# A change to a kernel

A Trainium2 kernel in raw Bass. Each change is traced through the code before it is run; then its result is given, and at the end why.

## The inputs

From the reference program:

~~~python
kernel_name = 'mk_seq_preln_d4_jaxref_r8_07a5ff'
~~~

The reference program's inputs, by name, type and shape:

~~~text
L0_attn_x: float32 [16, 256, 128]
L0_attn_Wqkv: float32 [384, 128]
L0_attn_Wproj: float32 [128, 128]
L0_attn_bproj: float32 [128]
L0_ffn_w_gate: int32 [384, 128]
L0_ffn_w_up: int32 [384, 128]
L0_ffn_w_down: int32 [128, 384]
L1_attn_Wqkv: float32 [128, 384]
L1_attn_bqkv: float32 [384]
L1_attn_Wout: float32 [128, 128]
L1_attn_bout: float32 [128]
L1_ffn_router_w: float32 [16, 128]
L1_ffn_correction_bias: float32 [16]
L1_ffn_gate_w: float32 [16, 128, 32]
L1_ffn_up_w: float32 [16, 128, 32]
L1_ffn_down_w: float32 [16, 32, 128]
L1_ffn_shared_gate_w: float32 [256, 128]
L1_ffn_shared_up_w: float32 [256, 128]
L1_ffn_shared_down_w: float32 [128, 256]
L2_attn_in_proj_w: float32 [128, 128]
L2_attn_conv_w: float32 [128, 1, 4]
L2_attn_conv_b: float32 [128]
L2_attn_W_q: float32 [128, 128]
L2_attn_W_k: float32 [128, 128]
L2_attn_W_v: float32 [128, 128]
L2_attn_W_alpha: float32 [128, 128]
L2_attn_b_alpha: float32 [128]
L2_attn_W_beta: float32 [128, 128]
L2_attn_b_beta: float32 [128]
L2_attn_out_proj_w: float32 [128, 128]
L2_ffn_W1: float32 [512, 128]
L2_ffn_b1: float32 [512]
L2_ffn_W2: float32 [128, 512]
L2_ffn_b2: float32 [128]
L3_attn_Wr: float32 [128, 2]
L3_attn_br: float32 [2]
L3_attn_step_bias: float32 [3]
L3_attn_ln1_g: float32 [128]
L3_attn_ln1_b: float32 [128]
L3_attn_ln2_g: float32 [128]
L3_attn_ln2_b: float32 [128]
L3_attn_ls1: float32 [128]
L3_attn_ls2: float32 [128]
L3_attn_Wqkv: float32 [128, 384]
L3_attn_Wout: float32 [128, 128]
L3_attn_Wgate: float32 [128, 128]
L3_attn_Win_ssm: float32 [128, 256]
L3_attn_conv_w: float32 [128, 1, 4]
L3_attn_conv_b: float32 [128]
L3_attn_Wout_ssm: float32 [128, 128]
L3_attn_Wg: float32 [128, 8]
L3_attn_W1: float32 [8, 128, 256]
L3_attn_W2: float32 [8, 256, 128]
L3_attn_W3: float32 [8, 128, 256]
L3_ffn_router_kernel_DE: float32 [128, 8]
L3_ffn_kernel_gating_EDF: float32 [8, 128, 256]
L3_ffn_kernel_up_EDF: float32 [8, 128, 256]
L3_ffn_kernel_down_EFD: float32 [8, 256, 128]
~~~

## The kernel

This version passes the check below. Parts that the changes do not touch are left out, as marked.

~~~python
from contextlib import ExitStack
import numpy as np
import concourse.bass as bass
from concourse import mybir
F32 = mybir.dt.float32
F32R = mybir.dt.float32r
BF16 = mybir.dt.bfloat16
I32 = mybir.dt.int32
ALU = mybir.AluOpType
ACT = mybir.ActivationFunctionType
AX = mybir.AxisListType
P = 128
BATCH, T, C = 16, 256, 128
# ... lines 14 to 16 left out
H, HD = 16, 8
# ... lines 18 to 39 left out
        self.sem, self.per, self.base = sem, per, base
    def at(self, it, k=None):
        return self.base + it * self.per + (self.per if k is None else k)
# ... lines 43 to 59 left out
        self.ps = ctx.enter_context(nc.psum_tensor("ps", [P, 8, 512], F32))
        self.X = self.sb("X", [P, TILES, C])
        self.XT = self.sb("XT", [P, TILES * P])
# ... lines 63 to 70 left out
        at = 4096
# ... lines 72 to 86 left out
        self.logits = self.sb("logits", [P, TILES, 16])
# ... lines 88 to 94 left out
    def sb(self, name, shape, dt=F32):
# ... lines 96 to 109 left out
        at, views = 0, {}
# ... lines 111 to 116 left out
        out, at = [], 0
# ... lines 118 to 145 left out
class Norm:
    def __init__(self, k, tiles, bank, router=None, tail_t=None, scale=None, shift=None, src=None):
        self.k, self.J, self.bank, self.router, self.tail_t = k, tiles, bank, router, tail_t
# ... lines 149 to 164 left out
    def normalise(self, dve, it):
        k = self.k
        dve.wait_ge(self.e["rstd_ready"].sem, self.e["rstd_ready"].at(it))
        if begun(it):
            dve.wait_ge(self.e["turned"].sem, self.e["turned"].at(it - 1))
# ... lines 170 to 183 left out
    def pool_keep(self, pool, it):
        k = self.k
        pool.wait_ge(self.e["xt_ready"].sem, self.e["xt_ready"].at(it))
        k.step(pool)
        pool.tensor_copy(k.XT[:, bass.ts(it, self.J * P)], self.tail_t).then_inc(self.e["kept"].sem, 1)
# ... lines 189 to 192 left out
    def pe(self, pe, it):
        k = self.k
        pe.wait_ge(self.e["xn_ready"].sem, self.e["xn_ready"].at(it))
        if begun(it):
            pe.wait_ge(self.e["xt_ready"].sem, self.e["xt_ready"].at(it - 1))
        for j in range(self.J):
            ins = pe.transpose(k.ps[:, self.bank, j * P:(j + 1) * P], k.xn[:, j, :], k.w["const"]["ident"])
        ins.then_inc(self.e["turned"].sem, 1)
    def pe_route(self, pe, it):
        k = self.k
        pe.wait_ge(self.e["xt_ready"].sem, self.e["xt_ready"].at(it))
        if begun(it):
            pe.wait_ge(self.e["logits_read"].sem, self.e["logits_read"].at(it - 1))
        n = self.router.shape[1]
        for j in range(self.J):
            ins = pe.matmul(k.ps[:, self.bank, j * n:(j + 1) * n], self.tail_t[:, j * P:(j + 1) * P], self.router,
                            start=True, stop=True)
        ins.then_inc(self.e["logits_ready"].sem, 1)
    def act(self, act, it):
        k = self.k
        act.wait_ge(self.e["turned"].sem, self.e["turned"].at(it))
        src = k.ps[:, self.bank, 0:self.J * P]
        if self.router is not None:
            if begun(it):
                act.wait_ge(self.e["kept"].sem, self.e["kept"].at(it - 1))
            if begun(it):
                act.wait_ge(self.e["logits_ready"].sem, self.e["logits_ready"].at(it - 1))
# ... lines 220 to 222 left out
        if self.scale is None:
            act.activation(dst, src, ACT.Copy).then_inc(self.e["xt_ready"].sem, 1)
        else:
            act.activation(dst, src, ACT.Identity, bias=self.shift, scale=self.scale).then_inc(self.e["xt_ready"].sem, 1)
    def act_route(self, act, it):
        k = self.k
        n = self.router.shape[1]
        act.wait_ge(self.e["logits_ready"].sem, self.e["logits_ready"].at(it))
        for j in range(self.J):
            ins = act.activation(k.logits[:, it * self.J + j, 0:n], k.ps[:, self.bank, j * n:(j + 1) * n], ACT.Copy)
        ins.then_inc(self.e["logits_read"].sem, 1)
def phase_setup(k):
    nc = k.nc
    ln = Norm(k, 4, 0)
    def sp(sp):
        for name in ("const", "l0"):
            sp.dma_start(k.wload[name], k.dram[name]).then_inc(k.arrive[name], 16)
        sp.dma_start(k.X[:, :, :], k.dram["x"]).then_inc(k.arrive["x"], 16)
# ... lines 241 to 265 left out
def phase_linear_attention(k):
    nc, ps, w, cst = k.nc, k.ps, k.w["l0"], k.w["const"]
    e = k.signals(NBLK, xs_ready=1, q_ready=1, kv_ready=1, neg_ready=2, exp_ready=2, phi_ready=1, v_ready=1,
                  prod_ready=1, bd_ready=1, out_ready=1, norm_ready=1, proj_ready=1, proj_read=1)
    ln = Norm(k, 4, 7)
# ... lines 271 to 277 left out
    def pool(pool):
        pool.memset(vb[:, :, 128:129], 1.0)
        def body(it, late):
# ... lines 281 to 283 left out
            pool.tensor_copy(xs, k.XT[:, bass.ts(it, BLK)]).then_inc(e["xs_ready"].sem, 1)
            late()
        over_late(pool, NBLK, body, lambda it: ln.pool(pool, it))
    def pe(pe):
        pe.wait_ge(k.arrive["l0"], 16)
        def body(it, late):
            if begun(it):
                pe.wait_ge(e["phi_ready"].sem, e["phi_ready"].at(it - 1))
            pe.matmul(ps[:, 0, :], w["wq"], k.XT[:, bass.ts(it, BLK)], start=True, stop=True).then_inc(e["q_ready"].sem, 1)
# ... lines 293 to 299 left out
            pe.wait_ge(e["v_ready"].sem, e["v_ready"].at(it))
# ... lines 301 to 307 left out
        def late(it, stage):
# ... lines 309 to 316 left out
            if stage == 1:
                pe.wait_ge(e["norm_ready"].sem, e["norm_ready"].at(it))
                if begun(it):
                    pe.wait_ge(e["proj_read"].sem, e["proj_read"].at(it - 1))
# ... lines 321 to 326 left out
    def act(act):
        def body(it, late):
# ... lines 329 to 335 left out
            act.activation(vb[:, :, 0:128].rearrange("p (b t) c -> p b t c", b=2), kpart(128),
                           ACT.Copy).then_inc(e["v_ready"].sem, 1)
            late()
        over_late(act, NBLK, body, lambda it: ln.act(act, it))
    def dve(dve):
# ... lines 341 to 363 left out
        def late(it, stage):
# ... lines 365 to 373 left out
            if stage == 1:
                dve.wait_ge(e["proj_ready"].sem, e["proj_ready"].at(it))
                dve.tensor_tensor(tmp, ps[:, 6, :].rearrange("p (j c) -> p j c", c=P),
                                  w["bproj"].rearrange("p (a c) -> p a c", a=1).broadcast_to([P, 4, P]),
                                  ALU.add).then_inc(e["proj_read"].sem, 1)
# ... lines 379 to 387 left out
def phase_ffn(k, w, chunks, per_y, func=ACT.Silu, b1=None, comb_t=None, routed=0, comb=None, finish=None, ln=None,
              pre=None, store=None):
    nc, ps = k.nc, k.ps
# ... lines 391 to 397 left out
    read, normed, turned, routes = (1, 4, 6, 8) if outs > 1 else (-1, 1, 2, 4)
# ... lines 399 to 454 left out
    def act(act):
# ... lines 456 to 480 left out
        def late(it, stage):
            if ln and stage == 0:
                ln.act(act, it)
            if ln and stage == 1 and ln.router is not None:
                ln.act_route(act, it)
# ... lines 486 to 546 left out
def row4(ap, n=4):
    return ap.rearrange("p (a c) -> p a c", a=1).broadcast_to([P, n, ap.shape[1]])
def pick_first_max(dve, v, code, work, picked):
    top, eq = work
    n, m = v.shape[1], v.shape[2]
    dve.tensor_reduce(top[:, 0:n], v, AX.X, ALU.max)
# ... lines 553 to 557 left out
    dve.tensor_reduce(top[:, n:2 * n], eq, AX.X, ALU.max)
# ... lines 559 to 565 left out
def spread_last(ap, m):
    return ap.rearrange("p (n a) -> p n a", a=1).broadcast_to([P, ap.shape[1], m])
def phase_route_groups(k, comb_t):
    nc, ps, cst, w = k.nc, k.ps, k.w["const"], k.w["l1f"]
    e = k.signals(1, bounded=1, score_exp=1, combined=1)
    t = k.signals(NBLK, staged=1, comb_turned=1, comb_kept=1)
    expn, score, sb, eq, picked, sel, top, gs, g1, g2, geq, stage = k.carve(
        (32, 16), (32, 16), (32, 16), (32, 16), (32, 16), (32, 16), (256,), (32, 4), (32, 4), (32, 4), (32, 4), (4, 16))
    def act(act):
        act.wait_ge(e["bounded"].sem, e["bounded"].at(0))
        act.activation(expn, expn, ACT.Exp, scale=-1.0).then_inc(e["score_exp"].sem, 1)
        def body(it):
            act.wait_ge(t["comb_turned"].sem, t["comb_turned"].at(it))
            act.activation(comb_t[0:16, bass.ts(it, BLK)], ps[0:16, 0, :], ACT.Copy).then_inc(t["comb_kept"].sem, 1)
        over(act, NBLK, body)
    def pe(pe):
        pe.wait_ge(e["combined"].sem, e["combined"].at(0))
        def body(it):
# ... lines 584 to 586 left out
            for j in range(4):
                ins = pe.transpose(ps[0:16, 0, j * P:(j + 1) * P], stage[:, j, :], cst["ident"])
# ... lines 589 to 598 left out
    def dve(dve):
        dve.wait_ge(k.arrive["l1f"], 16)
        dve.tensor_scalar(expn, k.logits[:, :, :], EXP_MIN, None, ALU.max).then_inc(e["bounded"].sem, 1)
# ... lines 602 to 609 left out
        dve.tensor_copy(sel, sb)
        dve.tensor_reduce(gs.rearrange("p n g -> p (n g)"), four(sb), AX.X, ALU.max)
        dve.drain()
        pick_first_max(dve, four(sel), cst["code4"], (top, four(eq)), four(picked))
        dve.tensor_reduce(g1.rearrange("p n g -> p (n g)"), four(sel), AX.X, ALU.max)
# ... lines 615 to 617 left out
        pick_first_max(dve, gs, cst["code4"], (top, geq), g1)
        pick_first_max(dve, gs, cst["code4"], (top, geq), g2)
# ... lines 620 to 624 left out
        dve.memset(sel, 0.0)
        dve.drain()
        for _ in range(4):
            pick_first_max(dve, sb, cst["code16"], (top, eq), picked)
            dve.tensor_tensor(sel, sel, picked, ALU.add)
            dve.drain()
        dve.tensor_tensor(sel, sel, score, ALU.mult)
        dve.drain()
        dve.tensor_reduce(top[:, 0:TILES], sel, AX.X, ALU.add)
# ... lines 634 to 638 left out
        dve.tensor_tensor(k.combine[:, :, :], sel, spread_last(top[:, TILES:2 * TILES], 16),
                          ALU.mult).then_inc(e["combined"].sem, 1)
    k.add_phase(pe=pe, act=act, dve=dve, pool=pool)
def phase_route_two(k, renormalise):
    cst = k.w["const"]
    e = k.signals(1, shifted=1, prob_exp=1)
    v, p, eq, picked, sel, top, pair = k.carve((32, 8), (32, 8), (32, 8), (32, 8), (32, 8), (128,), (2, 32))
    code8 = cst["code16"][:, 8:16]
# ... lines 647 to 654 left out
    def dve(dve):
        dve.tensor_reduce(top[:, 0:TILES], k.logits[:, :, 0:8], AX.X, ALU.max)
        dve.drain()
        dve.tensor_tensor(v, k.logits[:, :, 0:8], spread_last(top[:, 0:TILES], 8),
                          ALU.subtract).then_inc(e["shifted"].sem, 1)
        dve.wait_ge(e["prob_exp"].sem, e["prob_exp"].at(0))
        dve.tensor_reduce(top[:, 0:TILES], v, AX.X, ALU.add)
# ... lines 662 to 667 left out
        if soft:
            dve.tensor_reduce(pair[:, 0, :], p, AX.X, ALU.max)
        dve.drain()
        pick_first_max(dve, v, code8, (top, eq), sel)
        if soft:
            dve.tensor_reduce(pair[:, 1, :], v, AX.X, ALU.max)
# ... lines 674 to 676 left out
        if soft:
# ... lines 678 to 684 left out
            dve.tensor_tensor(sel, sel, spread_last(pair[:, 1, :], 8), ALU.mult)
            dve.tensor_tensor(picked, picked, spread_last(pair[:, 0, :], 8), ALU.mult)
            dve.drain()
            dve.tensor_tensor(k.combine[:, :, 0:8], sel, picked, ALU.add)
        else:
            dve.tensor_tensor(sel, sel, picked, ALU.add)
            dve.drain()
            dve.tensor_tensor(sel, sel, p, ALU.mult)
            dve.drain()
            dve.tensor_reduce(top[:, 0:TILES], sel, AX.X, ALU.add)
# ... lines 695 to 699 left out
            dve.tensor_tensor(k.combine[:, :, 0:8], sel, spread_last(top[:, TILES:2 * TILES], 8), ALU.mult)
# ... lines 701 to 707 left out
def phase_attention(k, name, w, biased, causal, finish, ln):
    nc, ps, cst = k.nc, k.ps, k.w["const"]
    e = k.signals(BATCH, qk_ready=1, qk_high=2, qk_split=2, nat_ready=8, max_ready=8, comb_ready=2, mt_turned=2,
                  mt_kept=2, st_ready=8, prob_ready=8, pv_done=4, v_ready=1, v_kept=1, o_kept=1, o_turned=1,
                  heads_ready=1, heads_turned=1, heads_kept=1, proj_ready=1, proj_read=1)
    spread = k.signals(BATCH // 2, qk_even_front=128, qk_even_back=128, qk_odd_front=128, qk_odd_back=128)
    prep = k.signals(1, bias_here=512, wout_here=256)
    PT, on, oT, tmp = k.carve((2, 4, 512), (2, 128), (256,), (2, 128), base=k.scr)
    Vp, ob = k.carve((2, 8, 96), (512,), base=k.scr2[:, 6144:8704])
    wqk, wo, rd = k.carve((2, 128), (128,), (4, 8), base=k.scr2[:, 8960:9728])
    nf, bqk = k.carve((2, 2, 8), (2,), base=k.small[:, 0:64])
    vh = Vp.rearrange("p b a (h c) -> p b a h c", h=2)
    qa, ka, split, mt, comb, sel = k.carve((2, 4, 256), (2, 4, 256), (2, 4, 256), (2, 256), (2, 2, 4, 32), (2, 2, 128),
                                           base=k.scr_r)
    i100, mnat = k.mpack[:, 0:128], k.mpack[:, 128:640]
    steps = [(b, s) for b in range(-2, BATCH + 1) for s in range(8)]
    def has(c):
        return 0 <= c < BATCH
    def here(c, half):
        return spread["qk_" + ("even", "odd")[c % 2] + ("_front", "_back")[half]]
# ... lines 728 to 731 left out
    def sp(sp):
        sp.wait_ge(k.arrive[name], 16)
        for n, src in enumerate(("bq", "bk")):
            for r in range(4):
                for g in range(4):
                    at = 64 * (g // 2) + 16 * r + g % 2
                    if biased:
# ... lines 739 to 743 left out
        for c in range(BATCH):
            for half in range(2):
                if half == 0:
                    sp.wait_ge(e["qk_split"].sem, e["qk_split"].at(c))
                if has(c - 2):
                    sp.wait_ge(e["st_ready"].sem, e["st_ready"].at(c - 2, 4 * half + 4))
                sig = here(c, half)
                for n, dst, parts in ((0, qa, (0, 0, 1, 1)), (1, ka, (2, 3, 2, 3))):
                    for slot in range(4):
                        sp.dma_start(dst[slot:P:4, c % 2, 2 * half:2 * half + 2, :].bitcast(F32),
                                     split[64 * half:64 * half + 64, c % 2, parts[slot], :].bitcast(F32)).then_inc(sig.sem, 16)
    def pool(pool):
        pool.wait_ge(k.arrive[name], 16)
        pool.memset(Vp, 0.0)
# ... lines 758 to 761 left out
        for n, src in enumerate(("wq", "wk")):
            four = w[src].rearrange("p (r h g s d) -> p h r d g s", r=4, h=2, g=2, s=4)
            for half in range(2):
                pool.tensor_scalar(wqk[:, n, 64 * half:64 * half + 64].rearrange("p (r d g) -> p r d g", r=4, g=2),
                                   four[:, half, :, :, :, 0], float(HD) ** -0.5 if n == 0 else 1.0, None, ALU.mult)
        pool.drain()
        for par in range(2):
            for at in (0, 32):
                pool.memset(vh[:, par, :, :, at + HD:at + 2 * HD], 1.0)
        if biased:
            pool.wait_ge(prep["bias_here"].sem, prep["bias_here"].at(0))
            pool.tensor_scalar(bqk[:, 0:1], bqk[:, 0:1], float(HD) ** -0.5, None, ALU.mult)
# ... lines 774 to 776 left out
        def combined(c, half):
            pool.wait_ge(e["max_ready"].sem, e["max_ready"].at(c, 4 * half + 4))
            if has(c - 1):
                pool.wait_ge(e["mt_turned"].sem, e["mt_turned"].at(c - 1, half + 1))
            k.step(pool)
            four = nf[:, half].rearrange("p q (a c) -> p q a c", a=1).broadcast_to([P, 2, 4, 8])
            pool.tensor_copy(comb[:, half, :, :, 0:8], four)
            pool.drain()
            pool.tensor_tensor(comb[:, half, :, :, 8:16], four, comb[:, half, :, :, 0:8].bitcast(F32),
                               ALU.subtract).then_inc(e["comb_ready"].sem, 1)
        for b in range(-1, BATCH + 1):
            if has(b):
                combined(b, 1)
            if has(b - 1):
                ln.pool_rstd(pool, b - 1)
            if has(b + 1):
                combined(b + 1, 0)
            if has(b - 1):
                ln.pool_keep(pool, b - 1)
    def pe(pe):
        pe.wait_ge(k.ready[name], 1)
        pe.wait_ge(k.ready[name + "_sel"], 1)
        pe.wait_ge(prep["wout_here"].sem, prep["wout_here"].at(0))
        pe.wait_ge(k.arrive["mask"], 16)
        pe.wait_ge(k.arrive["l1f"], 16)
        def turned_scores(b, s, turn):
            g, x, half, par = s // 2, s % 2, s // 4, b % 2
            pair = (2 * x, 2 * x + 1)
# ... lines 805 to 832 stand in the diff
            g, x, par = p // 2, p % 2, c % 2
            if turn == 0:
# ... lines 835 to 881 stand in the diff
        def project(c):
            if has(c - 2):
# ... lines 884 to 891 stand in the diff
            ins.then_inc(e["qk_ready"].sem, 1)
        def turn_maxima(c, half):
            pe.wait_ge(e["comb_ready"].sem, e["comb_ready"].at(c, half + 1))
            if half:
# ... lines 896 to 905 stand in the diff
            ins.then_inc(e["mt_turned"].sem, 1)
        def project_out(c):
            pe.wait_ge(e["heads_kept"].sem, e["heads_kept"].at(c))
            for t in range(2):
# ... lines 910 to 928 stand in the diff
                if has(b):
# ... lines 930 to 959 stand in the diff
            g, x = s // 2, s % 2
            act.wait_ge(e["st_ready"].sem, e["st_ready"].at(b, s + 1))
            if g >= 2:
# ... lines 963 to 969 stand in the diff
            if has(c - 2):
                act.wait_ge(here(c, 0).sem, here(c, 0).at(c // 2 - 1))
                act.wait_ge(here(c, 1).sem, here(c, 1).at(c // 2 - 1))
            for n in range(2):
                act.activation(split[:, c % 2, 2 * n, :], ps[:, 7, n * 256:n * 256 + 256], ACT.Identity,
                               bias=bqk[:, n:n + 1]).then_inc(e["qk_high"].sem, 1)
        def keep_maxima(c, half):
            act.wait_ge(e["mt_turned"].sem, e["mt_turned"].at(c, half + 1))
            if has(c - 1):
                act.wait_ge(e["st_ready"].sem, e["st_ready"].at(c - 1, 4 * half + 4))
            act.activation(mt[:, half, :], ps[:, 7, 0:256], ACT.Copy).then_inc(e["mt_kept"].sem, 1)
        def keep_values(c):
            act.wait_ge(e["v_ready"].sem, e["v_ready"].at(c))
            if has(c - 2):
# ... lines 984 to 990 stand in the diff
            if has(c - 1):
                act.wait_ge(e["o_turned"].sem, e["o_turned"].at(c - 1))
            act.activation(ob, ps[:, 6, :], ACT.Copy).then_inc(e["o_kept"].sem, 1)
        def keep_heads(c):
            act.wait_ge(e["heads_turned"].sem, e["heads_turned"].at(c))
# ... lines 996 to 1021 stand in the diff
        code = tmp[:, 0, 0:8]
        for gm in range(2):
            dve.tensor_reduce(code[:, 2 * gm:2 * gm + 1], rows_of(4 * gm), AX.X, ALU.add)
            dve.tensor_reduce(code[:, 2 * gm + 1:2 * gm + 2], rows_of(4 * gm + 8), AX.X, ALU.add)
        dve.tensor_reduce(code[:, 4:5], cst["ident"][:, 16:128:32], AX.X, ALU.add)
        dve.drain()
        for gm in range(2):
            dve.tensor_tensor(code[:, 5 + gm:6 + gm], code[:, 2 * gm:2 * gm + 1], code[:, 2 * gm + 1:2 * gm + 2], ALU.add)
        dve.drain()
        for gm in range(2):
            dve.tensor_copy(sel[:, gm, 0, :], code[:, 5 + gm:6 + gm].broadcast_to([P, P]))
            dve.tensor_scalar(sel[:, gm, 1, :], code[:, 5 + gm:6 + gm].broadcast_to([P, P]), code[:, 4:5], None, ALU.add)
        dve.drain().then_inc(k.ready[name + "_sel"], 1)
        dve.wait_ge(k.ready[name], 1)
        def maxima(c, p):
            half, at = p // 4, 4 * ((p // 2) % 2) + 2 * (p % 2)
            dve.wait_ge(e["nat_ready"].sem, e["nat_ready"].at(c, p + 1))
# ... lines 1039 to 1045 stand in the diff
                dve.wait_ge(here(c, 0).sem, here(c, 0).at(c // 2 - 1))
                dve.wait_ge(here(c, 1).sem, here(c, 1).at(c // 2 - 1))
            dve.wait_ge(e["qk_high"].sem, e["qk_high"].at(c))
            for n in range(2):
                dve.scalar_tensor_tensor(split[:, c % 2, 2 * n + 1, :], ps[:, 7, n * 256:n * 256 + 256], bqk[:, n:n + 1],
                                         split[:, c % 2, 2 * n, :].bitcast(F32), ALU.add,
                                         ALU.subtract).then_inc(e["qk_split"].sem, 1)
        def normalised(c):
# ... lines 1054 to 1060 stand in the diff
                ins = dve.tensor_tensor(on.rearrange("p t (a m d) -> p m t a d", m=2, d=HD)[:, m],
                                        turned[:, 2 * m:2 * m + 2, :, 0, :],
                                        rd[:, 2 * m:2 * m + 2, :].rearrange("p t (a u) -> p t a u", u=1).broadcast_to(
                                            [P, 2, 8, HD]), ALU.mult)
            ins.then_inc(e["heads_ready"].sem, 1)
        for b, s in steps:
            if has(nat_of(b, s)[0]):
# ... lines 1068 to 1076 stand in the diff
            if s == 6 and has(b - 1):
                ln.normalise(dve, b - 1)
    k.add_phase(pool=pool, pe=pe, act=act, dve=dve, sp=sp)
def conv_taps(dve, c, x, cw, cb):
    dve.tensor_scalar(c, x, cw[:, 3:4], cb, ALU.mult, ALU.add)
    for n in range(1, 4):
        dve.drain()
        dve.scalar_tensor_tensor(c[:, :, n:T], x[:, :, 0:T - n], cw[:, 3 - n:4 - n], c[:, :, n:T], ALU.mult, ALU.add)
    dve.drain()
def two(ap):
    return ap.rearrange("p (s t) -> p s t", s=2)
def phase_delta_inputs(k, qkv, alpha, beta):
    nc, ps, w = k.nc, k.ps, k.w["l2a"]
    e = k.signals(NBLK, xp_ready=1, conv_ready=1, conv_gate=1, xc_ready=1, five_ready=1, gates_ready=1,
                  gates_kept=1, squares=1, norms_ready=1, inverse_norms=1, five_read=1)
    c, sg, xc, gz, sq, n2, rn, ab = k.carve(
        (512,), (512,), (512,), (2, 4, 128), (4, 256), (4, 4), (4, 4), (16,))
    def pe(pe):
        pe.wait_ge(k.arrive["l2a"], 16)
        def body(it, late):
            if begun(it):
                pe.wait_ge(e["conv_ready"].sem, e["conv_ready"].at(it - 1))
            pe.matmul(ps[:, 0, :], w["win"], k.XT[:, bass.ts(it, BLK)], start=True,
# ... lines 1100 to 1128 left out
    def dve(dve):
# ... lines 1130 to 1138 left out
        def late(it):
# ... lines 1140 to 1143 left out
            dve.tensor_reduce(n2.rearrange("p a b -> p (a b)"), sq.rearrange("p a (b d) -> p (a b) d", d=64), AX.X, ALU.add)
# ... lines 1145 to 1147 left out
            dve.tensor_reduce(ab, gz.rearrange("p a j (h d) -> p (a j h) d", d=64), AX.X, ALU.add)
# ... lines 1149 to 1168 left out
def phase_decays(k, alpha, la, gam):
    ps, cst = k.ps, k.w["const"]
# ... lines 1171 to 1178 left out
    def pe(pe):
        pe.wait_ge(e["logs"].sem, e["logs"].at(0))
        flat = la.rearrange("p t h -> p (t h)")
        pe.matmul(ps[:, 0, 0:64], cst["upinc"], flat, start=True, stop=True)
        pe.matmul(ps[:, 0, 64:128], cst["gt"], flat, start=True, stop=True).then_inc(e["log_sums"].sem, 1)
    k.add_phase(dve=dve, act=act, pe=pe)
def phase_delta_rule(k, qkv, beta, la, gam):
    nc, ps, cst, w = k.nc, k.ps, k.w["const"], k.w["l2a"]
    LV = 7
    e = k.signals(NBLK, copied=1, values_copied=1, carried_kept=1, qk_turned=1, qk_kept=1, gt_ready=1, ratio_sum=1, ratio_exp=1, ratio_ready=1,
                  tri_ready=1, lx_ready=2 * LV, lx_masked=2 * LV, upd_ready=2 * LV, x_grown=2 * LV, u0_ready=1,
                  u0_kept=1, s_ready=1, s_kept=1, carry_ready=1, rhs_ready=1, u1_ready=1, u1_kept=1, o_ready=1,
                  o_kept=1, o_turned=1, oT_kept=1, proj_ready=1, proj_read=1)
    ln = Norm(k, 4, 7)
    nat, kqT, ratio = k.carve((4, 4, 128), (4, 3, 128), (8, 128))
    s2 = k.scr2
    at = [0]
    def more(*shape):
        n = int(np.prod(shape))
        v = s2[:, at[0]:at[0] + n]
        at[0] += n
        names = "abcd"[:len(shape)]
        if len(shape) == 1:
            return v
        return v.rearrange("p (" + " ".join(names) + ") -> p " + " ".join(names), **dict(zip(names[1:], shape[1:])))
# ... lines 1204 to 1206 left out
    U, S, R, QS, O, oT, kqc = more(4, 128), more(2, 128), more(2, 128), more(2, 128), more(4, 128), more(512,), more(2, 2, 128)
    bv = nat[:, :, 3, :]
    wkt = more(4, 128)
    assert at[0] <= s2.shape[1], at
# ... lines 1211 to 1214 left out
    def pool(pool):
        def body(it, late):
# ... lines 1217 to 1224 left out
            for j in range(4):
# ... lines 1226 to 1228 left out
                for h in range(2):
                    ins = pool.tensor_tensor(slg[:, unit(j, h), :], cst["gt"],
# ... lines 1231 to 1233 left out
            pool.tensor_tensor(ratio, ratio, row4(cst["upinc"], 8), ALU.mult).then_inc(e["ratio_ready"].sem, 1)
# ... lines 1235 to 1251 left out
    def pe(pe):
        def body(it, late):
            pe.wait_ge(e["copied"].sem, e["copied"].at(it))
            for t in range(4):
                for n in range(3):
                    ins = pe.transpose(ps[:, t, n * P:(n + 1) * P], nat[:, t, n, :], cst["ident"])
            ins.then_inc(e["qk_turned"].sem, 1)
            late(0)
            for t in range(4):
                for h in range(2):
                    ins = pe.matmul(ps[:, 4 + h, t * P:(t + 1) * P], slg[:, unit(t, h), :], cst["upinc"],
# ... lines 1263 to 1274 left out
            for l in range(LV):
                for hf in range(2):
                    if l:
                        pe.wait_ge(e["x_grown"].sem, e["x_grown"].at(it, 2 * (l - 1) + hf + 1))
                    for n in range(4):
                        un = 4 * hf + n
                        rhs = Xm[:, un, :] if l else cst["ident"]
                        ins = pe.matmul(ps[:, 3 * hf, n * P:(n + 1) * P], tri[:, un, 0, :], rhs, start=True, stop=True)
                    ins.then_inc(e["lx_ready"].sem, 1)
                for hf in range(2):
                    pe.wait_ge(e["lx_masked"].sem, e["lx_masked"].at(it, 2 * l + hf + 1))
                    for n in range(4):
# ... lines 1287 to 1290 left out
                        ins = pe.matmul(ps[:, 3 * hf + 2, n * P:(n + 1) * P], T1[:, un, :],
                                        XTm[:, un, :] if l else cst["ident"], start=True, stop=True)
# ... lines 1293 to 1298 left out
        def late(it, stage):
            if stage == 0:
                pe.wait_ge(e["values_copied"].sem, e["values_copied"].at(it))
                if begun(it):
                    pe.wait_ge(e["proj_read"].sem, e["proj_read"].at(it - 1))
                for b in range(2):
                    for h in range(2):
                        ins = pe.matmul(ps[:, 6, b * P + 64 * h:b * P + 64 * h + 64], XTm[:, unit(2 * b, h), :],
                                        bv[:, 2 * b, hs(h)], start=True, stop=True)
                ins.then_inc(e["u0_ready"].sem, 1)
            if stage == 1:
                if begun(it):
                    pe.wait_ge(ln.e["xt_ready"].sem, ln.e["xt_ready"].at(it - 1))
# ... lines 1312 to 1315 left out
            if stage == 2:
# ... lines 1317 to 1335 left out
                pe.wait_ge(e["o_kept"].sem, e["o_kept"].at(it))
                for t in range(4):
                    ins = pe.transpose(ps[:, 7, t * P:(t + 1) * P], O[:, t, :], cst["ident"])
                ins.then_inc(e["o_turned"].sem, 1)
# ... lines 1340 to 1347 left out
    def act(act):
        def body(it, late):
# ... lines 1350 to 1354 left out
            act.activation(kqT.rearrange("p t n c -> p t (n c)"), ps[:, 0:4, 0:384], ACT.Copy).then_inc(e["qk_kept"].sem, 1)
# ... lines 1356 to 1362 left out
        def late(it, stage):
            if stage == 0:
                act.wait_ge(e["u0_ready"].sem, e["u0_ready"].at(it))
                act.activation(U.rearrange("p (b c) d -> p c b d", c=2)[:, 0], tiles4(ps[:, 6, 0:256]),
                               ACT.Copy).then_inc(e["u0_kept"].sem, 1)
            if stage == 1:
                act.wait_ge(e["u1_ready"].sem, e["u1_ready"].at(it))
                act.activation(U.rearrange("p (b c) d -> p c b d", c=2)[:, 1], tiles4(ps[:, 7, 0:256]),
                               ACT.Copy).then_inc(e["u1_kept"].sem, 1)
                act.wait_ge(e["o_turned"].sem, e["o_turned"].at(it))
                act.activation(oT, ps[:, 7, :], ACT.Copy).then_inc(e["oT_kept"].sem, 1)
                ln.act(act, it)
        over_staged(act, NBLK, body, late, 2)
    def dve(dve):
        def body(it, late):
# ... lines 1378 to 1388 left out
            for l in range(LV):
                mask = cst["lvl"][:, l * P:(l + 1) * P]
# ... lines 1391 to 1396 left out
                for hf in range(2):
                    us = slice(4 * hf, 4 * hf + 4)
                    dve.wait_ge(e["upd_ready"].sem, e["upd_ready"].at(it, 2 * l + hf + 1))
                    if l == 0:
                        dve.tensor_tensor(Xm[:, us, :], row4(cst["ident"]), T1[:, us, :], ALU.subtract)
                        ins = dve.tensor_tensor(XTm[:, us, :], row4(cst["ident"]), tiles4(ps[:, 3 * hf + 2, :]), ALU.subtract)
# ... lines 1403 to 1412 left out
        def late(it, stage):
            if stage == 0:
                dve.wait_ge(e["s_ready"].sem, e["s_ready"].at(it))
                dve.tensor_tensor(S, tiles4(ps[:, 7, 0:256]), row4(cst["bd64"], 2), ALU.mult).then_inc(e["s_kept"].sem, 1)
# ... lines 1417 to 1424 left out
                dve.tensor_tensor(R, bv.rearrange("p (b c) d -> p c b d", c=2)[:, 1], R, ALU.subtract).then_inc(e["rhs_ready"].sem, 1)
# ... lines 1426 to 1430 left out
                dve.drain().then_inc(e["o_kept"].sem, 1)
            if stage == 1:
# ... lines 1433 to 1435 left out
                dve.drain().then_inc(e["proj_read"].sem, 1)
# ... lines 1437 to 1441 left out
def phase_ternary(k, names):
    ps, cst, w = k.ps, k.w["const"], k.w["l2f"]
# ... lines 1444 to 1473 left out
def phase_mix_inputs(k, xp, ssm, gate, wsum, rest):
    nc, ps, w, cst = k.nc, k.ps, k.w["l3a"], k.w["const"]
# ... lines 1476 to 1479 left out
    def pool(pool):
        def body(it):
# ... lines 1482 to 1484 left out
            pool.tensor_copy(xs, k.XT[:, bass.ts(it, BLK)]).then_inc(e["xs_ready"].sem, 1)
# ... lines 1486 to 1563 left out
def eight_layers(nc, dram):
    with ExitStack() as ctx:
        k = Kernel(nc, ctx, dram)
        region = lambda at, n: k.region[:, at:at + n * TILES].rearrange("p (t c) -> p t c", t=TILES)
        X = k.X
# ... lines 1569 to 1584 left out
        def add_attention(dve, it, y, tmp, e):
            dve.tensor_tensor(tmp, y, row4(k.w["l1a"]["bout"], 2), ALU.add).then_inc(e["proj_read"].sem, 1)
# ... lines 1587 to 1590 left out
        tail_t = k.scr2[:, 8704:8960]
# ... lines 1592 to 1614 left out
        def blend(dve, it, y, tmp, e):
            tl = bass.ts(it, 2)
            dve.tensor_tensor(tmp, y, gate[:, tl, :], ALU.mult).then_inc(e["proj_read"].sem, 1)
# ... lines 1618 to 1653 left out
        def store(e):
            def sp(sp):
                def body(it):
                    sp.wait_ge(e["rows_done"].sem, e["rows_done"].at(it))
                    sp.dma_start(dram["out"][:, bass.ts(it, 4), :], X[:, bass.ts(it, 4), :]).then_inc(k.stored, 16)
# ... lines 1659 to 1681 left out
    ln = Norm(k, 4, 7, scale=w["g1"], shift=w["be1"], src=lambda t: xp[:, t, :])
# ... lines 1683 to 1747 left out
def layout(x):
# ... lines 1749 to 1754 left out
    w["l1a"] = dict(wq=heads_four(qkv[:, 0:128]), wk=heads_four(qkv[:, 128:256]), wv=qkv[:, 256:384],
                    wout=heads_halves(g("L1_attn_Wout")), bq=heads_four_bias(b[0:128]), bk=heads_four_bias(b[128:256]),
                    bv=rows(b[256:384]), bout=rows(g("L1_attn_bout")))
# ... lines 1758 to 1802 left out
~~~

## The check

Each version is built for the chip and then run in the instruction-level simulator with its race detector on. The run must end, and the outputs must be finite and agree with the reference within bounds. A version can fail by a data race, a semaphore race, a deadlock, NaN or inf, wrong values, a read of memory that it has not written, or a refusal by the build. The simulator fills memory that was never written with NaN and refuses most reads of bytes that still belong to an earlier tile.

## Change 1, to the kernel above

~~~diff
--- before.py
+++ after.py
@@ -805,28 +805,28 @@
             if turn == 0:
                 if s % 4 == 0:
                     pe.wait_ge(e["mt_kept"].sem, e["mt_kept"].at(b, half + 1))
-                if s >= 2:
-                    pe.wait_ge(e["prob_ready"].sem, e["prob_ready"].at(b, s - 1))
+                if s:
+                    pe.wait_ge(e["prob_ready"].sem, e["prob_ready"].at(b, s))
                 elif has(b - 1):
-                    pe.wait_ge(e["prob_ready"].sem, e["prob_ready"].at(b - 1, s + 7))
+                    pe.wait_ge(e["prob_ready"].sem, e["prob_ready"].at(b - 1))
             if turn in (1, 2):
                 kt = turn - 1
                 for r in pair:
                     t = slice(32 * r, 32 * r + 32)
-                    pe.matmul(ps[:, 2 + r, kt * 256:kt * 256 + 256], ka[t, par, g, kt * P:kt * P + P], qa[t, par, g, :],
+                    pe.matmul(ps[:, 4 + r % 2, kt * 256:kt * 256 + 256], ka[t, par, g, kt * P:kt * P + P], qa[t, par, g, :],
                               start=(kt == 0), stop=False, skip_group_check=True)
             if turn == 3:
                 for kt in range(2):
                     for r in pair:
                         t = slice(32 * r, 32 * r + 32)
-                        ins = pe.matmul(ps[:, 2 + r, kt * 256:kt * 256 + 256], sel[t, g % 2, kt, :], mt[t, half, :],
+                        ins = pe.matmul(ps[:, 4 + r % 2, kt * 256:kt * 256 + 256], sel[t, g % 2, kt, :], mt[t, half, :],
                                         start=False, stop=not causal, skip_group_check=True)
                 if not causal:
                     ins.then_inc(e["st_ready"].sem, 1)
             if turn == 4 and causal:
                 for r in pair:
                     for kt in range(2):
-                        ins = pe.matmul(ps[:, 2 + r, kt * 384:kt * 384 + P], mnat[:, 0:P], i100,
+                        ins = pe.matmul(ps[:, 4 + r % 2, kt * 384:kt * 384 + P], mnat[:, 0:P], i100,
                                         start=False, stop=True, skip_group_check=True)
                 ins.then_inc(e["st_ready"].sem, 1)
         def scores(c, p, turn):
@@ -835,47 +835,49 @@
                 if p % 4 == 0:
                     sig = here(c, p // 4)
                     pe.wait_ge(sig.sem, sig.at(c // 2))
-                if p:
-                    pe.wait_ge(e["max_ready"].sem, e["max_ready"].at(c, p))
+                if p >= 2:
+                    pe.wait_ge(e["max_ready"].sem, e["max_ready"].at(c, p - 1))
                 elif has(c - 1):
-                    pe.wait_ge(e["max_ready"].sem, e["max_ready"].at(c - 1))
+                    pe.wait_ge(e["max_ready"].sem, e["max_ready"].at(c - 1, p + 7))
             if turn in (1, 2):
                 qt = turn - 1
                 for a in range(2):
                     t = slice(32 * (2 * x + a), 32 * (2 * x + a) + 32)
-                    ins = pe.matmul(ps[:, a, qt * 256:qt * 256 + 256], qa[t, par, g, qt * P:qt * P + P], ka[t, par, g, :],
+                    ins = pe.matmul(ps[:, 2 * x + a, qt * 256:qt * 256 + 256], qa[t, par, g, qt * P:qt * P + P], ka[t, par, g, :],
                                     start=(qt == 0), stop=not causal, skip_group_check=True)
                 if turn == 2 and not causal:
                     ins.then_inc(e["nat_ready"].sem, 1)
             if turn == 4 and causal:
                 for a in range(2):
-                    pe.matmul(ps[:, a, 0:256], i100, mnat[:, 0:256], start=False, stop=True, skip_group_check=True)
-                    ins = pe.matmul(ps[:, a, 384:512], i100, mnat[:, 384:512], start=False, stop=True, skip_group_check=True)
+                    pe.matmul(ps[:, 2 * x + a, 0:256], i100, mnat[:, 0:256], start=False, stop=True, skip_group_check=True)
+                    ins = pe.matmul(ps[:, 2 * x + a, 384:512], i100, mnat[:, 384:512], start=False, stop=True,
+                                    skip_group_check=True)
                 ins.then_inc(e["nat_ready"].sem, 1)
-        def values(c, g):
-            pe.wait_ge(e["prob_ready"].sem, e["prob_ready"].at(c, 2 * g + 2))
-            if g == 0:
-                pe.wait_ge(e["v_kept"].sem, e["v_kept"].at(c))
-                if has(c - 1):
-                    pe.wait_ge(e["heads_ready"].sem, e["heads_ready"].at(c - 1))
+        def values(c, g, kt):
+            if kt == 0:
+                pe.wait_ge(e["prob_ready"].sem, e["prob_ready"].at(c, 2 * g + 2))
+                if g == 0:
+                    pe.wait_ge(e["v_kept"].sem, e["v_kept"].at(c))
+                    if has(c - 1):
+                        pe.wait_ge(e["o_kept"].sem, e["o_kept"].at(c - 1))
             at, col = at_window(g), 256 * (g % 2)
-            for kt in range(2):
-                for r in range(4):
-                    ins = pe.matmul(ps[32 * r:32 * r + 32, 6, col:col + 256], Vp[:, c % 2, 4 * kt + r, at:at + 32],
-                                    PT[:, g % 2, r, kt * 256:kt * 256 + 256], start=(g == 0 and kt == 0),
-                                    stop=(g >= 2 and kt == 1), tile_position=(0, 32 * r), skip_group_check=True)
-            ins.then_inc(e["pv_done"].sem, 1)
+            for r in range(4):
+                ins = pe.matmul(ps[32 * r:32 * r + 32, 6, col:col + 256], Vp[:, c % 2, 4 * kt + r, at:at + 32],
+                                PT[:, g % 2, r, kt * 256:kt * 256 + 256], start=(g == 0 and kt == 0),
+                                stop=(g >= 2 and kt == 1), tile_position=(0, 32 * r), skip_group_check=True)
+            if kt:
+                ins.then_inc(e["pv_done"].sem, 1)
         def turn_values(c):
             pe.wait_ge(e["o_kept"].sem, e["o_kept"].at(c))
-            for n in range(4):
-                ins = pe.transpose(ps[:, 6, n * P:(n + 1) * P], ob[:, n * P:(n + 1) * P], cst["ident"])
-            ins.then_inc(e["o_turned"].sem, 1)
-        def turn_heads(c):
-            pe.wait_ge(e["heads_ready"].sem, e["heads_ready"].at(c))
             if has(c + 1):
                 pe.wait_ge(e["mt_kept"].sem, e["mt_kept"].at(c + 1, 2))
             if has(c - 1):
                 pe.wait_ge(ln.e["logits_read"].sem, ln.e["logits_read"].at(c - 1))
+            for n in range(4):
+                ins = pe.transpose(ps[:, 7, n * P:(n + 1) * P], ob[:, n * P:(n + 1) * P], cst["ident"])
+            ins.then_inc(e["o_turned"].sem, 1)
+        def turn_heads(c):
+            pe.wait_ge(e["heads_ready"].sem, e["heads_ready"].at(c))
             for t in range(2):
                 ins = pe.transpose(ps[:, 7, t * P:(t + 1) * P], on[:, t, :], cst["ident"])
             ins.then_inc(e["heads_turned"].sem, 1)
@@ -884,8 +886,10 @@
                 pe.wait_ge(e["mt_kept"].sem, e["mt_kept"].at(c - 2, 1))
             if has(c - 1):
                 pe.wait_ge(e["qk_split"].sem, e["qk_split"].at(c - 1))
+            if has(c - 2):
+                pe.wait_ge(e["v_kept"].sem, e["v_kept"].at(c - 2))
             if has(c - 4):
-                pe.wait_ge(ln.e["logits_read"].sem, ln.e["logits_read"].at(c - 4))
+                pe.wait_ge(ln.e["xt_ready"].sem, ln.e["xt_ready"].at(c - 4))
             x = k.XT[:, c * 256:c * 256 + 256]
             for n in range(2):
                 ins = pe.matmul(ps[:, 7, n * 256:n * 256 + 256], wqk[:, n, :], x, start=True, stop=True)
@@ -896,10 +900,17 @@
                 if has(c + 2):
                     pe.wait_ge(e["qk_split"].sem, e["qk_split"].at(c + 2))
                 if has(c - 2):
-                    pe.wait_ge(ln.e["logits_read"].sem, ln.e["logits_read"].at(c - 2))
-                pe.wait_ge(e["mt_kept"].sem, e["mt_kept"].at(c, 1))
+                    pe.wait_ge(ln.e["xt_ready"].sem, ln.e["xt_ready"].at(c - 2))
+                pe.wait_ge(e["v_kept"].sem, e["v_kept"].at(c))
             else:
-                pe.wait_ge(e["v_kept"].sem, e["v_kept"].at(c))
+                if has(c - 2):
+                    pe.wait_ge(e["proj_read"].sem, e["proj_read"].at(c - 2))
+                if has(c - 1):
+                    pe.wait_ge(e["mt_kept"].sem, e["mt_kept"].at(c - 1, 2))
+                if has(c - 3):
+                    pe.wait_ge(ln.e["logits_read"].sem, ln.e["logits_read"].at(c - 3))
+                if has(c + 1):
+                    pe.wait_ge(e["qk_split"].sem, e["qk_split"].at(c + 1))
             for qt in range(2):
                 ins = pe.transpose(ps[:, 7, qt * P:qt * P + P],
                                    comb[:, half, qt].rearrange("p a c -> p (a c)").bitcast(F32), cst["ident"])
@@ -910,19 +921,21 @@
                 ins = pe.matmul(ps[:, 7, t * P:(t + 1) * P], oT[:, t * P:(t + 1) * P], wo, start=True, stop=True)
             ins.then_inc(e["proj_ready"].sem, 1)
         def project_values(c):
-            if has(c - 2):
-                pe.wait_ge(e["proj_read"].sem, e["proj_read"].at(c - 2))
+            for t in range(2):
+                out = ps[:, 7, 256 + t * P:256 + (t + 1) * P]
+                ins = pe.matmul(out, k.XT[:, c * 256 + t * P:c * 256 + t * P + P], w["wv"], start=True, stop=not biased)
+                if biased:
+                    ins = pe.matmul(out, cst["upinc"][0:1, :], w["bv"][0:1, :], start=False, stop=True)
+            ins.then_inc(e["v_ready"].sem, 1)
+        def route(c):
+            pe.wait_ge(ln.e["xt_ready"].sem, ln.e["xt_ready"].at(c))
             if has(c - 1):
-                pe.wait_ge(e["mt_kept"].sem, e["mt_kept"].at(c - 1, 2))
-            if has(c + 1):
-                pe.wait_ge(e["qk_split"].sem, e["qk_split"].at(c + 1))
-            for t in range(2):
-                ins = pe.matmul(ps[:, 7, t * P:(t + 1) * P], k.XT[:, c * 256 + t * P:c * 256 + t * P + P], w["wv"],
-                                start=True, stop=not biased)
-                if biased:
-                    ins = pe.matmul(ps[:, 7, t * P:(t + 1) * P], cst["upinc"][0:1, :], w["bv"][0:1, :], start=False,
-                                    stop=True)
-            ins.then_inc(e["v_ready"].sem, 1)
+                pe.wait_ge(ln.e["logits_read"].sem, ln.e["logits_read"].at(c - 1))
+            n = ln.router.shape[1]
+            for j in range(2):
+                ins = pe.matmul(ps[:, 7, 256 + j * n:256 + (j + 1) * n], ln.tail_t[:, j * P:(j + 1) * P], ln.router,
+                                start=True, stop=True)
+            ins.then_inc(ln.e["logits_ready"].sem, 1)
         for b, s in steps:
             c, p = nat_of(b, s)
             for turn in range(5):
@@ -930,30 +943,29 @@
                     turned_scores(b, s, turn)
                 if has(c):
                     scores(c, p, turn)
-            if s == 0 and has(b - 2):
-                ln.pe_route(pe, b - 2)
             if s == 1 and has(b + 2):
                 project(b + 2)
             if s == 2 and has(b):
                 turn_maxima(b, 1)
-            if s == 2 and has(b - 1):
+            if s == 2 and has(b - 2):
+                route(b - 2)
+            if s == 3 and has(b - 1):
                 turn_values(b - 1)
-            if s == 3 and has(b - 1):
+            if s == 4 and has(b - 1):
                 turn_heads(b - 1)
-            if s == 4 and has(b - 1):
+            if s == 5 and has(b - 1):
                 project_out(b - 1)
-            if s == 5 and has(b + 1):
-                project_values(b + 1)
             if s == 6 and has(b + 1):
                 turn_maxima(b + 1, 0)
+                project_values(b + 1)
             if s == 7 and has(b - 1):
                 if has(b + 1):
-                    pe.wait_ge(e["mt_kept"].sem, e["mt_kept"].at(b + 1, 1))
+                    pe.wait_ge(e["v_kept"].sem, e["v_kept"].at(b + 1))
                 pe.wait_ge(e["proj_read"].sem, e["proj_read"].at(b - 1))
                 ln.pe(pe, b - 1)
-            if s % 2 and has(b if s > 1 else b - 1):
-                values(*((b, s // 2 - 1) if s > 1 else (b - 1, 3)))
-        ln.pe_route(pe, BATCH - 1)
+            if has(b if s > 1 else b - 1):
+                values(*((b, s // 2 - 1, s % 2) if s > 1 else (b - 1, 3, s)))
+        route(BATCH - 1)
     def act(act):
         act.wait_ge(k.ready[name], 1)
         def exponentials(b, s):
@@ -963,7 +975,7 @@
                 act.wait_ge(e["pv_done"].sem, e["pv_done"].at(b, g - 1))
             elif has(b - 1):
                 act.wait_ge(e["pv_done"].sem, e["pv_done"].at(b - 1, g + 3))
-            act.activation(PT[:, g % 2, 2 * x:2 * x + 2, :], ps[:, 2 + 2 * x:4 + 2 * x, :],
+            act.activation(PT[:, g % 2, 2 * x:2 * x + 2, :], ps[:, 4:6, :],
                            ACT.Exp).then_inc(e["prob_ready"].sem, 1)
         def high(c):
             act.wait_ge(e["qk_ready"].sem, e["qk_ready"].at(c))
@@ -984,7 +996,7 @@
                 act.wait_ge(e["pv_done"].sem, e["pv_done"].at(c - 2))
             for m in range(2):
                 ins = act.activation(vh[:, c % 2, :, m, :].rearrange("p a (n c) -> p a n c", c=16)[:, :, 0:3:2, 0:HD],
-                                     ps[:, 7, 0:256].rearrange("p (a n m d) -> p m a n d", n=2, m=2, d=HD)[:, m], ACT.Copy)
+                                     ps[:, 7, 256:512].rearrange("p (a n m d) -> p m a n d", n=2, m=2, d=HD)[:, m], ACT.Copy)
             ins.then_inc(e["v_kept"].sem, 1)
         def keep_sums(c):
             act.wait_ge(e["pv_done"].sem, e["pv_done"].at(c))
@@ -996,26 +1008,30 @@
             if has(c - 1):
                 act.wait_ge(e["proj_ready"].sem, e["proj_ready"].at(c - 1))
             act.activation(oT, ps[:, 7, 0:256], ACT.Copy).then_inc(e["heads_kept"].sem, 1)
+        def keep_logits(c):
+            act.wait_ge(ln.e["logits_ready"].sem, ln.e["logits_ready"].at(c))
+            n = ln.router.shape[1]
+            act.activation(k.logits[:, 2 * c:2 * c + 2, 0:n], ps[:, 7, 256:256 + 2 * n].rearrange("p (j n) -> p j n", n=n),
+                           ACT.Copy).then_inc(ln.e["logits_read"].sem, 1)
         for b, s in steps:
             if has(b):
                 exponentials(b, s)
-            if s == 0 and has(b - 2):
-                ln.act_route(act, b - 2)
             if s == 1 and has(b + 2):
                 high(b + 2)
             if s == 1 and has(b - 1):
                 keep_sums(b - 1)
             if s == 2 and has(b):
                 keep_maxima(b, 1)
-            if s == 3 and has(b - 1):
+            if s == 2 and has(b - 2):
+                keep_logits(b - 2)
+            if s == 4 and has(b - 1):
                 keep_heads(b - 1)
-            if s == 5 and has(b + 1):
-                keep_values(b + 1)
             if s == 6 and has(b + 1):
                 keep_maxima(b + 1, 0)
+                keep_values(b + 1)
             if s == 7 and has(b - 1):
                 ln.act(act, b - 1)
-        ln.act_route(act, BATCH - 1)
+        keep_logits(BATCH - 1)
     def dve(dve):
         dve.wait_ge(k.arrive["const"], 16)
         rows_of = lambda at: cst["ident"][:, at:at + 100:33]
@@ -1039,7 +1055,7 @@
             if p % 4 == 0 and has(c - 1):
                 dve.wait_ge(e["comb_ready"].sem, e["comb_ready"].at(c - 1, half + 1))
             dve.tensor_reduce(nf[:, half, :, at:at + 2].rearrange("p q a -> p a q"),
-                              ps[:, 0:2, :].rearrange("p a (q s) -> p a q s", q=2), AX.X, ALU.max,
+                              ps[:, 2 * (p % 2):2 * (p % 2) + 2, :].rearrange("p a (q s) -> p a q s", q=2), AX.X, ALU.max,
                               negate=True).then_inc(e["max_ready"].sem, 1)
         def low(c):
             if has(c - 2):
@@ -1054,7 +1070,7 @@
             dve.wait_ge(e["o_turned"].sem, e["o_turned"].at(c))
             if has(c - 1):
                 dve.wait_ge(e["heads_turned"].sem, e["heads_turned"].at(c - 1))
-            turned = ps[:, 6, :].rearrange("p (n a u d) -> p n a u d", a=8, u=2, d=HD)
+            turned = ps[:, 7, :].rearrange("p (n a u d) -> p n a u d", a=8, u=2, d=HD)
             dve.reciprocal(rd, turned[:, :, :, 1, 0])
             dve.drain()
             for m in range(2):
@@ -1068,9 +1084,9 @@
                 maxima(*nat_of(b, s))
             if s == 1 and has(b + 2):
                 low(b + 2)
-            if s == 2 and has(b - 1):
+            if s == 3 and has(b - 1):
                 normalised(b - 1)
-            if s == 4 and has(b - 1):
+            if s == 5 and has(b - 1):
                 dve.wait_ge(e["proj_ready"].sem, e["proj_ready"].at(b - 1))
                 finish(dve, b - 1, ps[:, 7, 0:256].rearrange("p (t c) -> p t c", c=P), tmp, e)
                 ln.stats(dve, b - 1)
~~~

### Trace

1. Hunks in order.
- turned_scores: banks `2 + r` become `4 + r % 2`; the prob_ready wait moves from `s - 1` to `s`.
- scores: banks `a` become `2 * x + a`; the max_ready wait moves from `p` to `p - 1`.
- values: one kt per call; bank 6; the heads_ready wait becomes o_kept.
- turn_values: output moves from bank 6 to all of bank 7, and gains the mt_kept and logits_read waits that turn_heads gave up.
- project: adds a v_kept wait; its logits_read wait becomes xt_ready.
- turn_maxima: waits rearranged, still bank 7 columns 0:256.
- project_values: moves to bank 7 columns 256:512 and loses all three waits.
- route replaces pe_route: bank 7, columns from 256.
- PE, ACT and DVE schedules shift; route and turn_maxima(b,1) now share step 2, turn_maxima(b+1,0) and project_values(b+1) share step 6.
- exponentials reads banks 4:6; keep_values reads columns 256:512; keep_logits replaces act_route; maxima reads banks `2 * (p % 2)`; normalised reads bank 7.

2. Does a single pair of banks suffice for turned scores? At s=0, x=0 uses rows 0 and 1 in banks 4 and 5. At s=1, rows 2 and 3 reuse the same banks. The line `pe.wait_ge(e["prob_ready"].sem, e["prob_ready"].at(b, s))` needs s exponentials finished, so the read for s-1 is over before the next write. At s=0 of a later b, `at(b - 1)` is the full eight. Within one step the two row tiles hit different banks, so the row-tile rule on shared banks is met. Since the read follows st_ready, this place is ordered.

3. Natural scores: p=0 writes banks 0 and 1, p=1 banks 2 and 3, p=2 banks 0 and 1 again. At p=2 the wait is max_ready at 1, meaning p=0 has been reduced; p=7 waits for 6, meaning p=5. For p=0, `at(c - 1, p + 7)` is 7, covering old p=6; p=1 gets 8, covering old p=7. The reader's slice `2 * (p % 2)` names the same pair as x. The indices agree.

4. values in two calls: at s=2 (b,0,0), at s=3 (b,0,1), at s=0 of b+1 (b,3,0), at s=1 (b,3,1). `start=(g == 0 and kt == 0)` opens bank 6 once on each column tile. The g=1 columns 256:512 then begin on cleared bits, and g=2 and 3 accumulate. Reuse needs keep_sums of c-1, and `o_kept.at(c - 1)` supplies it; the transposes no longer touch bank 6. PT slot reuse waits on pv_done: exponentials (b,4) needs (b,1), posted at PE step 3, before PE step 4. No cycle appears.

5. Bank 7, step 1 and step 3. project(b+2) waits for mt_kept(b,1), qk_split(b+1), v_kept(b) and xt_ready(b-2), the last posted by ln.act at step 7 of b-1. turn_values(b-1) at step 3 waits for mt_kept(b,2) and logits_read(b-2), both ACT reads of step 2. The DVE read in normalised posts heads_ready before turn_heads writes. keep_heads posts heads_kept before project_out writes. finish posts proj_read, and turn_maxima(b+1,0) at step 6 waits for `proj_read.at(c - 2)`, which is b-1. These accesses are serial.

6. Could the step-2 or step-6 order deadlock? ACT at step 6 does keep_maxima(b+1,0), which needs mt_turned, then keep_values, which needs v_ready; PE posts them in that order. At step 2, ACT does keep_maxima(b,1) and then keep_logits(b-2), matching turn_maxima and route. ln.act(b-1) needs logits_ready(b-2), posted at step 2, before step 7. The final route(15) and keep_logits(15) pair too. The parts of the ln methods and nat_of that are left out are not decided here, but no cycle shows.

7. Step 6 and bank 7 as two halves. Take b=-1: PE runs turn_maxima(0,0), which ends with
`ins.then_inc(e["mt_turned"].sem, 1)`.
PE goes straight to project_values(0), whose body now begins with
`out = ps[:, 7, 256 + t * P:256 + (t + 1) * P]`
and a matmul, with no wait at all. ACT, released by mt_turned, runs
`act.activation(mt[:, half, :], ps[:, 7, 0:256], ACT.Copy).then_inc(e["mt_kept"].sem, 1)`.
So TensorE writes bank 7 on all 128 partitions while ScalarE reads bank 7 on all 128. Is anything ordering them? The mt_kept(0,1) increment is next awaited in turn_maxima(0,1) only through v_kept, later than these matmuls. The columns are disjoint, but the Trainium skill (PSUM page) says any two engines on one bank and quadrant at once collide, disjoint columns included, and asks for a guard by bank rather than by address. Nothing closes this.

8. Is the overlap real in time? The ACT copy begins only when the transposes are complete, which is just when the two matmuls of project_values, or four if biased, follow on the in-order PE queue. The ACT read has 256 columns per partition and can start while those matmuls run. ACT waits for has(c - 1) st_ready in later trips, which can delay its read, but still nothing separates it from the PE writes. In the first trip has(-1) is false, so there is no delaying wait.

9. Step 2 repeats the pattern: turn_maxima(b,1) is followed by route(b-2). route waits for xt_ready(b-2) and logits_read(b-3), neither being mt_kept(b,2). Its write at column 256 of bank 7 can meet keep_maxima(b,1) reading columns 0:256. From b=2 on, this is a second place. The other direction is guarded: turn_values waits for logits_read, and ln.pe waits for v_kept(b+1), which also follows keep_maxima on ACT.

10. Operands: `turned[...]` is the only PSUM input of the normalised tensor_tensor, and rd is SBUF; keep_logits is an ACT read of PSUM. Both are legal. Start flags in route and project_values clear bits of a bank whose other half is finished and not accumulating, so values stay right.

11. Weighing: banks 0 to 6, the indices, the PT slots and the semaphore order hold, and no wrong value or cycle was found. The unguarded pair in bank 7, project_values against keep_maxima at step 6, and then route against keep_maxima at step 2, remains. The forecast is a PSUM bank conflict reported as a data race, met first at b=-1, s=6; the remaining doubt is whether the detector judges bank 7 by bank or by bytes.

Verdict before the run: it fails with a data race (chance of passing: 27 in 100).

### Result

The version failed with a data race.

~~~text
PsumBankConflict: PSUM bank conflict (core 0): Activation READ(ps) and the earlier PE WRITE(ps) both use PSUM bank 7, partitions 0-31, and nothing orders them: the earlier instruction is PE instruction #433 and engine Activation is only synchronized with PE instructions through #430.
Prior Instruction I-1056 :  PE Matmult out=[dt.float32@ps_set+3968:[[4096, 128], [1, 128]]] in=[dt.float32@region_set+5760:[[12288, 128], [1, 128]], dt.float32@XT_set+128:[[4096, 128], [1, 128]]] start_tensor_calc=True stop_tensor_calc=False tile_size=(128, 128) tile_position=(0, 0) 
Current Instruction I-10163 : ACT Activation wait:S[mt_turned]>=1 out=[dt.float32r@scr_r_set+6144:[[8704, 128], [1, 256]]] in=[dt.float32@ps_set+3584:[[4096, 128], [1, 256]], 0, 1, 0] func=ActivationFunctionType.Copy  update:S[mt_kept]++1
~~~

## Trying a fix

Step 7 found this: PE #433 is the third of four biased matmuls of `project_values(0)`, writing 3968 = 7 * 512 + 384 behind transpose #430; ACT waits `mt_turned` >= 1 and reads from 3584. PE must await `mt_kept` first; step 9's `route` needs the same.

~~~diff
--- before.py
+++ after.py
@@ -922,4 +922,5 @@
             ins.then_inc(e["proj_ready"].sem, 1)
         def project_values(c):
+            pe.wait_ge(e["mt_kept"].sem, e["mt_kept"].at(c, 1))
             for t in range(2):
                 out = ps[:, 7, 256 + t * P:256 + (t + 1) * P]
@@ -929,4 +930,6 @@
             ins.then_inc(e["v_ready"].sem, 1)
         def route(c):
+            if has(c + 2):
+                pe.wait_ge(e["mt_kept"].sem, e["mt_kept"].at(c + 2, 2))
             pe.wait_ge(ln.e["xt_ready"].sem, ln.e["xt_ready"].at(c))
             if has(c - 1):
~~~

Each wait puts the ACT copy of the maxima before the next PE write to bank 7. ACT reaches `keep_maxima` in the same step, before `keep_values` or `keep_logits`, and needs only scores and transposes that PE has already issued, so no cycle should arise. `route(14)` and `route(15)` have no maxima before them. The remaining risk is a hidden conflict elsewhere in the moved schedule or in left-out lines. Chance of passing: 86 in 100.

The patched version passed the check.

The run confirms that the two waits together pass; the patched version was not run on a chip. The patch cures the fault. "PE must await `mt_kept` first" is too strong: the copy could instead wait for the matmuls. "needs only scores and transposes" is false: `high(b + 2)`, earlier in the ACT queue, waits for `qk_ready`. Given up is issuing these matmuls before the copy has finished. No run tested the `route` wait alone.

## Why change 1 failed

The deciding rule is in the Trainium skill's PSUM page: two engines are to be kept apart by bank and 32-partition quadrant, not by address.

Before the change, `project_values` stood in step 5, and the half-0 branch of `turn_maxima` waited for `v_kept` at c. For half 1, `turn_maxima` waited for `logits_read` at `c - 2`, after the route of step 0.

On a chip, accesses that overlap in time would do harm: the page reports `PSUM_COLLISION` and wrong data for colliding readers.

The trace in hindsight. Step 7 decided it, and its place b=-1, s=6 is the one that the run reported.

Two asides are false. "next awaited in turn_maxima(0,1) only through v_kept" is wrong: `turned_scores` waits directly on `mt_kept` at (0, 1) at b=0, s=0, and `project(2)` does so at s=1. Both come after the matmuls, so the conclusion stands. Step 8's remark that the `st_ready` wait can delay the read in later trips is false too: for `keep_maxima(b + 1, 0)` it asks for `st_ready` at (b, 4), which PE posts at step 3, before the step-6 transposes that post `mt_turned`, so it adds no delay.

The result settles step 11's doubt: the detector judges by bank, not by bytes. Step 9's second place, `route` against `keep_maxima(b, 1)`, was not the one reported, since the failing run stopped before it; the patched version closes it with the `mt_kept` wait in `route`. Step 6 left `nat_of` and parts of the ln methods undecided, and the passing run shows no deadlock there.

To carry over. When a change packs two results into separate column halves of one PSUM bank on the same 32-partition quadrant, check that a wait orders each engine's read of one half against the matmul that writes the other, even when that matmul is issued after the increment the reader waits on.
